# A change to a kernel

A Trainium2 kernel in raw Bass. Each change is traced through the code before it is run; then its result is given, and at the end why.

## The reference

~~~python
import numpy as np
import jax
import jax.numpy as jnp
def _softmax(x, axis=-1):
    return jax.nn.softmax(x, axis=axis)
def _gelu(x):
    return jax.nn.gelu(x, approximate=True)
def _silu(x):
    return jax.nn.silu(x)
def _sigmoid(x):
    return jax.nn.sigmoid(x)
def _layernorm(x, axis=-1, eps=1e-05):
    m = jnp.mean(x, axis=axis, keepdims=True)
    v = jnp.var(x, axis=axis, keepdims=True)
    return (x - m) / jnp.sqrt(v + eps)
def _scatter_add(tgt, idx, src, axis=0):
    return tgt.at[idx].add(src)
def _segment_sum(src, seg, n):
    return jax.ops.segment_sum(src, seg, n)
kernel_name = 'mk_adaln_d1_jaxref_r4_66eb12'
def setup_inputs(seed: int=0):
    np.random.seed(seed)
    _w = jnp.asarray
    def _L0_attn_setup():
        import jax, jax.numpy as jnp
        import numpy as np
        D_MODEL = 256
        N_HEADS = 16
        TOP_FACTOR = 5
        key = jax.random.key(seed)
        ks = jax.random.split(key, 9)
        B, L, D = (2, 1024, D_MODEL)
        s = 0.02
        return {'x': jax.random.normal(ks[0], (B, L, D), dtype=jnp.float32), 'Wq': jax.random.normal(ks[1], (D, D), dtype=jnp.float32) * s, 'bq': jnp.zeros((D,), dtype=jnp.float32), 'Wk': jax.random.normal(ks[2], (D, D), dtype=jnp.float32) * s, 'bk': jnp.zeros((D,), dtype=jnp.float32), 'Wv': jax.random.normal(ks[3], (D, D), dtype=jnp.float32) * s, 'bv': jnp.zeros((D,), dtype=jnp.float32), 'Wo': jax.random.normal(ks[4], (D, D), dtype=jnp.float32) * s, 'bo': jnp.zeros((D,), dtype=jnp.float32)}
    _L0_attn_in = _L0_attn_setup()
    def _L0_ffn_setup():
        import jax, jax.numpy as jnp
        import numpy as np
        H, F, E, TOPK = (256, 1024, 8, 2)
        B, S = (4, 256)
        key = jax.random.key(seed)
        ks = jax.random.split(key, 7)
        s_h = 1.0 / np.sqrt(H)
        s_f = 1.0 / np.sqrt(F)
        return {'x': jax.random.normal(ks[0], (B, S, H), dtype=jnp.float32), 'router_w': jax.random.uniform(ks[1], (H, E), jnp.float32, -s_h, s_h), 'router_b': jax.random.uniform(ks[2], (E,), jnp.float32, -s_h, s_h), 'w1': jax.random.uniform(ks[3], (E, H, F), jnp.float32, -s_h, s_h), 'b1': jax.random.uniform(ks[4], (E, F), jnp.float32, -s_h, s_h), 'w2': jax.random.uniform(ks[5], (E, F, H), jnp.float32, -s_f, s_f), 'b2': jax.random.uniform(ks[6], (E, H), jnp.float32, -s_f, s_f)}
    _L0_ffn_in = _L0_ffn_setup()
    _L0_c = _w((lambda *s: np.random.randn(*s).astype(np.float32) * 0.05)(2, 256))
    _L0_wmod = _w((lambda *s: np.random.randn(*s).astype(np.float32) * 0.05)(256, 6 * 256) * 256 ** (-0.5))
    _d = {'L0_attn_x': _L0_attn_in['x'], 'L0_attn_Wq': _L0_attn_in['Wq'], 'L0_attn_bq': _L0_attn_in['bq'], 'L0_attn_Wk': _L0_attn_in['Wk'], 'L0_attn_bk': _L0_attn_in['bk'], 'L0_attn_Wv': _L0_attn_in['Wv'], 'L0_attn_bv': _L0_attn_in['bv'], 'L0_attn_Wo': _L0_attn_in['Wo'], 'L0_attn_bo': _L0_attn_in['bo'], 'L0_ffn_router_w': _L0_ffn_in['router_w'], 'L0_ffn_router_b': _L0_ffn_in['router_b'], 'L0_ffn_w1': _L0_ffn_in['w1'], 'L0_ffn_b1': _L0_ffn_in['b1'], 'L0_ffn_w2': _L0_ffn_in['w2'], 'L0_ffn_b2': _L0_ffn_in['b2'], 'L0_c': _L0_c, 'L0_wmod': _L0_wmod}
    _x0 = _d['L0_attn_x']
    _d['L0_attn_x'] = jax.random.normal(jax.random.fold_in(jax.random.key(seed), 1), (2, 2048, 256), dtype=_x0.dtype)
    del _x0
    return _d
def reference(L0_attn_x, L0_attn_Wq, L0_attn_bq, L0_attn_Wk, L0_attn_bk, L0_attn_Wv, L0_attn_bv, L0_attn_Wo, L0_attn_bo, L0_ffn_router_w, L0_ffn_router_b, L0_ffn_w1, L0_ffn_b1, L0_ffn_w2, L0_ffn_b2, L0_c, L0_wmod):
    def _L0_attn_ref(x, Wq, bq, Wk, bk, Wv, bv, Wo, bo):
        import jax, jax.numpy as jnp
        import numpy as np
        D_MODEL = 256
        N_HEADS = 16
        TOP_FACTOR = 5
        B, L, D = x.shape
        H = N_HEADS
        hd = D // H
        BH = B * H
        top_u = max(1, L // TOP_FACTOR)
        def proj(W, b):
            y = x @ W.T + b
            return y.reshape(B, L, H, hd).transpose(0, 2, 1, 3).reshape(BH, L, hd)
        Q = proj(Wq, bq)
        K = proj(Wk, bk)
        V = proj(Wv, bv)
        query_norms = jnp.linalg.norm(Q, axis=2)
        _, top_idx = jax.lax.top_k(query_norms, top_u)
        Q_sel = jnp.take_along_axis(Q, top_idx[:, :, None], axis=1)
        scale = 1.0 / hd ** 0.5
        scores = jnp.einsum('bud,bld->bul', Q_sel, K) * scale
        attn = jax.nn.softmax(scores, axis=-1)
        out_sel = jnp.einsum('bul,bld->bud', attn, V)
        out_full = jnp.zeros((BH, L, hd), dtype=x.dtype)
        out_full = out_full.at[jnp.arange(BH)[:, None], top_idx].set(out_sel)
        out = out_full.reshape(B, H, L, hd).transpose(0, 2, 1, 3).reshape(B, L, D)
        return out @ Wo.T + bo
    def _L0_ffn_ref(x, router_w, router_b, w1, b1, w2, b2):
        import jax, jax.numpy as jnp
        import numpy as np
        H, F, E, TOPK = (256, 1024, 8, 2)
        B, S = (4, 256)
        bsz, seq, hid = x.shape
        xf = x.reshape(-1, hid)
        T = xf.shape[0]
        logits = xf @ router_w + router_b
        probs = jax.nn.softmax(logits, axis=-1)
        topk_w, topk_i = jax.lax.top_k(probs, TOPK)
        topk_w = topk_w / jnp.sum(topk_w, axis=-1, keepdims=True)
        gates = jnp.zeros((T, E), dtype=x.dtype)
        gates = gates.at[jnp.arange(T)[:, None], topk_i].set(topk_w)
        h = jax.nn.relu(jnp.einsum('th,ehf->tef', xf, w1) + b1)
        y = jnp.einsum('tef,efh->teh', h, w2) + b2
        out = jnp.einsum('te,teh->th', gates, y)
        return out.reshape(bsz, seq, hid)
    x = L0_attn_x
    mod = (_silu(L0_c) @ L0_wmod).reshape(L0_c.shape[0], 6, 1, -1)
    sa, ca, ga, sb, cb, gb = (mod[:, 0], mod[:, 1], mod[:, 2], mod[:, 3], mod[:, 4], mod[:, 5])
    ga = (2 * (ga >= 0) - 1) * jnp.maximum(jnp.abs(ga), 0.25)
    gb = (2 * (gb >= 0) - 1) * jnp.maximum(jnp.abs(gb), 0.25)
    h = _layernorm(x, axis=-1) * (1 + ca) + sa
    x = x + ga * _L0_attn_ref(h, L0_attn_Wq, L0_attn_bq, L0_attn_Wk, L0_attn_bk, L0_attn_Wv, L0_attn_bv, L0_attn_Wo, L0_attn_bo)
    h = _layernorm(x, axis=-1) * (1 + cb) + sb
    x = x + gb * _L0_ffn_ref(h, L0_ffn_router_w, L0_ffn_router_b, L0_ffn_w1, L0_ffn_b1, L0_ffn_w2, L0_ffn_b2)
    return x
_drawn_inputs = setup_inputs
def setup_inputs(seed=0):
    import zlib
    import numpy as np
    out = dict(_drawn_inputs(seed))
    spreads = {'L0_attn_bq': (0.0, 0.8),
     'L0_attn_bk': (0.0, 2.0),
     'L0_attn_bv': (0.0, 0.8),
     'L0_attn_bo': (0.0, 0.321)}
    factors = {'L0_attn_Wq': 8.0,
     'L0_attn_Wk': 8.0,
     'L0_attn_Wv': 8.0,
     'L0_attn_Wo': 8.0,
     'L0_ffn_router_b': 6.604,
     'L0_ffn_b1': 26.458,
     'L0_ffn_b2': 8.0}
    for name, (base, spread) in spreads.items():
        noise = np.random.default_rng([zlib.crc32(name.encode()), seed]).standard_normal(out[name].shape)
        drawn = base * np.exp(spread * noise) if base else spread * noise
        out[name] = jnp.asarray(drawn.astype(out[name].dtype))
    for name, factor in factors.items():
        out[name] = (out[name] * factor).astype(out[name].dtype)
    return out
~~~

## The kernel

This version passes the check below. Parts that the changes do not touch are left out, as marked.

~~~python
from contextlib import ExitStack
import concourse.bass as bass
from concourse import mybir
F32 = mybir.dt.float32
BF16 = mybir.dt.bfloat16
F16 = mybir.dt.float16
I32 = mybir.dt.int32
U32 = mybir.dt.uint32
ALU = mybir.AluOpType
ACT = mybir.ActivationFunctionType
AX = mybir.AxisListType.X
P = 128
B, L, D = 2, 2048, 256
# ... lines 14 to 17 left out
NT = B * TPB
KD = D // P
# ... lines 20 to 34 left out
E, F, TOPK = 8, 1024, 2
FB = F // P
MT = 256
SUB = MT // P
# ... lines 39 to 45 stand in the diff
        return
    eng.wait_ge(sem, value)
def places(nc, own, block):
# ... lines 49 to 52 left out
    def sem(name):
        sems.append(nc.alloc_semaphore(f"{block}_{name}"))
        return sems[-1]
    own.callback(clear)
    return (lambda name, shape, dt: own.enter_context(nc.sbuf_tensor(f"{block}_{name}", shape, dt)),
            lambda name, shape, dt: own.enter_context(nc.psum_tensor(f"{block}_{name}", shape, dt)),
            sem)
def pipeline(eng, stages, trips=NT):
# ... lines 61 to 79 left out
    def __init__(self, eng, sem, base=0):
        self.eng, self.sem, self.base, self.n = eng, sem, base, 0
# ... lines 82 to 85 left out
def setup_block(nc, ctx, io, cst):
    with ExitStack() as own:
        sb, ps, sem = places(nc, own, "setup")
# ... lines 89 to 111 left out
        with nc.Block() as block:
            @block.sync
            def _(sp):
                with nc.allow_non_contiguous_dma(reason="512 elements of the conditioning vector"):
                    for k in range(KD):
                        sp.dma_start(c_in[:, k * B:(k + 1) * B], io["c"][:, k * P:(k + 1) * P].rearrange("b p -> p b")).then_inc(c_here, 16)
                sp.dma_start(wmod[:, :, 0:2 * D], wv[:, :, 0:2 * D]).then_inc(scale_here, 16)
                sp.dma_start(x[:, 0:4, :], xv[:, 0:4, :]).then_inc(cst["x_here"][0], 16)
                sp.dma_start(wmod[:, :, 2 * D:6 * D], wv[:, :, 2 * D:6 * D]).then_inc(cst["rows_here"], 16)
                for i in range(1, 8):
                    sp.dma_start(x[:, 4 * i:4 * i + 4, :], xv[:, 4 * i:4 * i + 4, :]).then_inc(cst["x_here"][i], 16)
            @block.scalar
            def _(act):
                for i, w in enumerate(("Wq", "Wv", "Wk")):
                    act.dma_start(wnat[:, i, :, :], io[w].rearrange("(m p) i -> p m i", p=P)).then_inc(w_here[i], 16)
                for i, b in enumerate(("bq", "bv")):
                    act.dma_start(bias[:, i * D:(i + 1) * D], io[b].rearrange("(a n) -> a n", a=1).broadcast_to([P, D])).then_inc(bias_here, 16)
                with nc.allow_non_contiguous_dma(reason="256 elements of the bias of K"):
                    act.dma_start(bkt[:, :], io["bk"].rearrange("(k p) -> p k", p=P)).then_inc(bias_here, 16)
                act.wait_ge(c_here, 16 * KD)
                act.activation(c_exp[:, :], c_in[:, :], ACT.Exp, scale=-1.0).then_inc(exp_done, 1)
                for i in range(3):
                    act.wait_ge(wt_ps, i + 1)
                    act.activation(wt[:, :, i * D:(i + 1) * D], p_w[i][:, :].rearrange("p (k n) -> p k n", k=KD), ACT.Copy).then_inc(wt_done, 1)
            @block.gpsimd
            def _(pool):
                pool.memset(cst["zero"][:, :], 0.0)
                step = Chain(pool, g_step)
                pool.memset(cst["eps"][:, :], EPS).then_inc(const_done, 1)
                step(pool.memset(cst["ident"][:, :], 0.0))
                pool.affine_select(out=cst["ident"][:, :], in_=cst["ident"][:, :], compare_op=ALU.not_equal, fill=1.0,
                                   base=0, pattern=[[-1, P]], channel_multiplier=1).then_inc(const_done, 1)
                step(pool.memset(cst["identb"][:, :], 0.0))
                pool.affine_select(out=cst["identb"][:, :], in_=cst["identb"][:, :], compare_op=ALU.not_equal, fill=1.0,
                                   base=0, pattern=[[-1, P]], channel_multiplier=1).then_inc(const_done, 1)
            @block.tensor
            def _(pe):
# ... lines 149 to 175 left out
            def _(dve):
# ... lines 177 to 199 left out
def project_block(nc, ctx, io, cst):
    with ExitStack() as own:
        sb, ps, sem = places(nc, own, "project")
# ... lines 203 to 225 left out
        h_done, h_ps, ht_done = sem("h_done"), sem("h_ps"), sem("ht_done")
        qv_ps, y_done, v_done, part0_done, sq_done = sem("qv_ps"), sem("y_done"), sem("v_done"), sem("part0_done"), sem("sq_done")
# ... lines 228 to 240 left out
        with nc.Block() as block:
            @block.sync
            def _(sp):
                def save_q(t):
                    sp.wait_ge(part2_done, t + 1)
                    sp.dma_start(q3v[t], q3[t % 8][:, :, :, :].rearrange("p h r d -> p (h r d)")).then_inc(q_saved[t % 8], 16)
                def save_k(j):
                    b, l0 = divmod(j * 512, L)
                    for oc in range(KD):
                        sp.wait_ge(kpart2_done, KD * j + oc + 1)
                        for r in range(PARTS):
                            n0 = b * H + oc * (P // HD)
                            sp.dma_start(io["k3_d"][n0:n0 + P // HD, r, :, l0:l0 + 512], k3[j % 2][oc][:, r, :]).then_inc(k_saved[j % 2], 16)
                unrolled([None, None, None, None, None, None, None, None, save_q, None, None, last_of_block(save_k)])
                for i in range(8):
                    sp.wait_ge(q_saved[i], 16 * NT // 8)
                for i in range(2):
                    sp.wait_ge(k_saved[i], 16 * KD * PARTS * NB // 2)
            @block.vector
            def _(dve):
                def stats(j):
                    dve.wait_ge(cst["x_here"][j], 16)
# ... lines 263 to 304 left out
            def _(pool):
# ... lines 306 to 326 left out
            def _(act):
# ... lines 328 to 365 left out
            def _(pe):
# ... lines 367 to 396 left out
def select_block(nc, ctx, io, cst):
    with ExitStack() as own:
        sb, ps, sem = places(nc, own, "select")
# ... lines 400 to 418 left out
        before = sb("before", [P, P], F16)
# ... lines 420 to 445 left out
        with nc.Block() as block:
            @block.sync
            def _(sp):
                for c in range(CLEARS):
                    sp.dma_start(attn[c], cst["zero"][:, 0:W].unsqueeze(1).broadcast_to([P, NT // CLEARS, W])).then_inc(cleared, 16)
                sp.dma_start(io["mod_d"], cst["mod"][:, :, :]).then_inc(mod_saved, 16)
                sp.dma_start(io["q3_d"][B * L * H:, :], cst["zero"][:, 0:HELD * HD // 2].bitcast(BF16)).then_inc(mod_saved, 16)
                sp.wait_ge(mod_saved, 32)
                sp.wait_ge(cleared, 16 * CLEARS)
            @block.gpsimd
            def _(pool):
# ... lines 457 to 484 left out
            def _(pe):
# ... lines 486 to 488 left out
                                     cst["ident"][:, :], start=True, stop=True, tile_position=(0, N * s))
# ... lines 490 to 513 left out
            def _(dve):
# ... lines 515 to 593 left out
def attend_block(nc, ctx, io, cst):
    with ExitStack() as own:
        sb, ps, sem = places(nc, own, "attend")
# ... lines 597 to 637 left out
        def steps(eng, run):
            for c in range(U):
                run(c, c)
            with eng.Fori(1, N // U - 1) as i:
                for c in range(U):
                    run(U * i + c, c)
            for c in range(U):
                run(N - U + c, c)
        def has(n):
            return not isinstance(n, int) or 0 <= n < N
        with nc.Block() as block:
            @block.sync
            def _(sp):
                def load_k(n, u):
                    wait(sp, b_ps, TPB * (n - U + 1))
                    rows = io["k3_d"][bass.ds(n, 1)].rearrange("a r d l -> (a r d) l")
                    for at, count in STACK_K:
                        sp.dma_start(kt[u][at * HD:(at + count) * HD, :], rows[0:count * HD, :]).then_inc(k_here[u], 16)
                steps(sp, load_k)
            @block.gpsimd
            def _(pool):
# ... lines 659 to 710 left out
            def _(dve):
# ... lines 712 to 765 left out
            def _(act):
                def queries(n, u):
                    act.wait_ge(q_ps, n + 1)
                    wait(act, b_ps, TPB * (n - U + 1))
                    act.activation(qt[u][0:KR, 0:TOP], q_bank[0:KR, 0:TOP], ACT.Copy).then_inc(q_done, 1)
                def max_rows(n, u):
                    act.wait_ge(mrow_ps, n + 1)
                    act.activation(qt[u][KR:KR + 3, 0:TOP], p_mb[KR:KR + 3, 0:TOP], ACT.Copy).then_inc(mrow_done, 1)
# ... lines 774 to 777 left out
                def products(n):
                    act.wait_ge(pv_ps, GRP * (n + 1))
                    wait(act, out_ps, n)
                    act.activation(pvs[:, :], p_o[:, 0:TOP], ACT.Copy).then_inc(pvs_done, 1)
# ... lines 782 to 796 left out
            def _(pe):
# ... lines 798 to 907 left out
                steps(pe, run)
                values(N - 1, U - 1, GRP - 1)
                results(N - 1, U - 1)
def route_block(nc, ctx, io, cst):
    with ExitStack() as own:
        logit = own.enter_context(nc.sbuf_tensor("logit", [P, NT, E], F32))
        tiles = ExitStack()
# ... lines 915 to 920 stand in the diff
        rw = sb("rw", [P, KD, E], F32)
        rb = sb("rb", [P, E], F32)
# ... lines 923 to 940 left out
        row = lambda b, j: mod[:, bass.ds(b, 1), j * D:(j + 1) * D].rearrange("p a d -> p (a d)")
# ... lines 942 to 945 left out
        at_ps, at_done, y_ps, xb_done, x2_done, x2_saved = sem("at_ps"), sem("at_done"), sem("y_ps"), sem("xb_done"), sem("x2_done"), [sem(f"x2_saved{i}") for i in range(4)]
        mv_done, sd_done, xn_done, h2_done, h2_ps, h2t_done = sem("mv_done"), sem("sd_done"), sem("xn_done"), sem("h2_done"), sem("h2_ps"), sem("h2t_done")
        stats_turn = sem("stats_turn")
        l_ps, l_done, g_step, whi_done, wlo_done = sem("l_ps"), sem("l_done"), sem("g_step"), sem("whi_done"), sem("wlo_done")
        wt_ps, wt_done, res_step, norm_step = sem("wt_ps"), sem("wt_done"), sem("res_step"), sem("norm_step")
# ... lines 951 to 957 stand in the diff
        def piece(c):
            return wraw[c][:, :] if c < 2 else wraw[c][:, :].rearrange("p (b n) -> p b n", n=D)
        def wpart(e, c, part):
            if c < 2:
                return cst["w1"][:, bass.ds(e, 1), c, part, :].rearrange("p a f -> p (a f)")
            return cst["w2"][:, bass.ds(e, 1), (c - 2) * FB // 2:(c - 1) * FB // 2, part, :].rearrange("p a b n -> p (a b) n")
        with nc.Block() as block:
            @block.sync
            def _(sp):
# ... lines 967 to 974 left out
                def load(t, c):
                    wait(sp, at_ps, t - 3)
                    sp.dma_start(ain[c][:, :], attn[bass.ds(t, 1)].rearrange("a p d -> (a p) d")).then_inc(ain_here[c], 16)
                    wait(sp, x2_done, t - 3)
                    sp.dma_start(xin[c][:, :], xv[bass.ds(t, 1)].rearrange("a p d -> (a p) d")).then_inc(xin_here[c], 16)
                    e = t // 4
                    wait(sp, wlo_done, t - 3)
                    if c < 2:
                        src = w1v[:, bass.ds(e, 1), c, :]
                        dst = wraw[c][:, :].rearrange("p (a f) -> p a f", a=1)
                    else:
                        src = w2v[:, bass.ds(e, 1), c - 2, :, :].rearrange("p a b n -> p (a b) n")
                        dst = wraw[c][:, :].rearrange("p (b n) -> p b n", n=D)
                    sp.dma_start(dst, src).then_inc(w_here[c], 16)
                def save(t, c):
# ... lines 990 to 997 stand in the diff
                sp.wait_ge(spare_saved, 16 * SUB)
                for c in range(4):
                    sp.wait_ge(h2_saved[c], 16 * NT // 4)
                    sp.wait_ge(x2_saved[c], 16 * NT // 4)
            @block.tensor
            def _(pe):
                pe.wait_ge(const_here, 16 * (6 + E))
                for k in range(KD):
                    for m in range(KD):
                        pe.transpose(p_t[0][:, k * D + m * P:k * D + (m + 1) * P], wo[:, m, k * P:(k + 1) * P], cst["ident"][:, :])
                pe.transpose(p_t[1][:, 0:E * FB], b1n[:, :], cst["ident"][0:E * FB, 0:E * FB]).then_inc(wt_ps, 1)
                pe.wait_ge(wt_done, 1 + B)
                def turn(t, c):
                    pe.wait_ge(ain_here[c], 16 * (t // 4 + 1))
                    wait(pe, at_done, t - 1)
                    for k in range(KD):
                        last = pe.transpose(p_t[c % 2][:, k * P:(k + 1) * P], ain[c][:, k * P:(k + 1) * P], cst["ident"][:, :])
                    last.then_inc(at_ps, 1)
                def project(t, c):
# ... lines 1017 to 1020 left out
                    last.then_inc(y_ps, 1)
                def turn_h(t, c):
                    pe.wait_ge(h2_done, t + 1)
# ... lines 1024 to 1035 left out
            def _(act):
                act.wait_ge(wt_ps, 1)
                act.activation(cst["b1t"][:, :], p_t[1][:, 0:E * FB], ACT.Copy).then_inc(wt_done, 1)
                def copy_at(t, c):
                    act.wait_ge(at_ps, t + 1)
                    wait(act, y_ps, t - 1)
                    act.activation(at[c % 2][:, :], p_t[c % 2][:, 0:D], ACT.Copy).then_inc(at_done, 1)
                    act.wait_ge(w_here[c], 16 * (t // 4 + 1))
                    e = t // 4
                    act.activation(wpart(e, c, 0), piece(c), ACT.Copy, scale=WSCALE).then_inc(whi_done, 1)
                def deviation(t, c):
# ... lines 1047 to 1053 stand in the diff
                pipeline(act, [copy_at, None, deviation, None, None, copy_h])
            @block.gpsimd
            def _(pool):
# ... lines 1057 to 1060 left out
                def bias(t, c):
                    pool.wait_ge(xin_here[c], 16 * (t // 4 + 1))
                    pool.tensor_tensor(xin[c][:, :], xin[c][:, :], boga[:, bass.ds(t // TPB, 1), :].rearrange("p a d -> p (a d)"), ALU.add).then_inc(xb_done, 1)
# ... lines 1064 to 1070 stand in the diff
                pipeline(pool, [bias, None, None, None, modulate])
            @block.vector
            def _(dve):
# ... lines 1074 to 1078 left out
                def residual(t, c):
                    one = Chain(dve, res_step, t)
                    dve.wait_ge(y_ps, t + 1)
# ... lines 1082 to 1087 left out
                    dve.sem_inc(stats_turn, 1)
                    dve.bn_aggr(mv[c][:, :], st[:, :]).then_inc(mv_done, 1)
                def cut(t, c):
                    dve.wait_ge(whi_done, t + 1)
                    dve.scalar_tensor_tensor(out=wpart(t // 4, c, 1), in0=piece(c), scalar=WSCALE, in1=wpart(t // 4, c, 0),
                                             op0=ALU.mult, op1=ALU.subtract).then_inc(wlo_done, 1)
                def normal(t, c):
                    one = Chain(dve, norm_step, t)
                    dve.wait_ge(sd_done, t + 1)
# ... lines 1097 to 1106 stand in the diff
            SH = [P, NT, E]
            rev, w, l2, posn = sb("rev", SH, F32), sb("w", SH, F32), sb("l2", SH, F32), sb("posn", SH, F32)
# ... lines 1109 to 1111 left out
            both = sb("both", SH, BF16)
            upper, full = sb("upper", [P, P], BF16), sb("full", [P, P], BF16)
            keep, te, incl, excl = (sb(x_, [P, E, NT], F32) for x_ in ("keepf", "te", "incl", "excl"))
            ci = sb("ci", [P, E], I32)
# ... lines 1116 to 1131 left out
            hot_done, id_ps, gate_done, gate_saved = sem("hot_done"), sem("id_ps"), sem("gate_done"), sem("gate_saved")
            gate = sb("gate", [P, NT, TOPK], F32)
            pm = ps("p_rank", [P, 512], F32)
            const_done, g_step, v_step, both_done = sem("const_done"), sem("g_step"), sem("v_step"), sem("both_done")
# ... lines 1136 to 1145 left out
            with nc.Block() as block:
                @block.gpsimd
                def _(pool):
                    step = Chain(pool, g_step)
                    pool.iota(rev[:, :, :], [[0, NT], [-1, E]], base=E, channel_multiplier=0, allow_small_or_imprecise_dtypes=True)
                    pool.iota(jt[:, :, :], [[1, TILES], [0, E]], base=0, channel_multiplier=0, allow_small_or_imprecise_dtypes=True)
                    pool.iota(ramp[:, :], [[1, P]], base=0, channel_multiplier=0, allow_small_or_imprecise_dtypes=True)
                    pool.iota(idle[:, :].rearrange("p (t s) -> p t s", s=SUB), [[0, TILES], [P, SUB]], base=ROWS, channel_multiplier=1, allow_small_or_imprecise_dtypes=True)
                    pool.iota(code[:, :, :, 0], [[0, NT], [0, TOPK]], base=0, channel_multiplier=1, allow_small_or_imprecise_dtypes=True)
                    pool.iota(code[:, :, :, 1], [[1, NT], [NT, TOPK]], base=1, channel_multiplier=0, allow_small_or_imprecise_dtypes=True)
                    pool.memset(full[:, :], 1.0)
                    pool.memset(onesE[:, :], 1.0)
                    step(pool.memset(keep[:, :, :], 1.0))
                    step(pool.memset(keep[:, :, 0], 0.0))
                    step(pool.memset(upper[:, :], 0.0))
                    pool.affine_select(out=upper[:, :], in_=upper[:, :], compare_op=ALU.is_ge, fill=1.0, base=0,
                                       pattern=[[-1, P]], channel_multiplier=1).then_inc(const_done, 1)
                @block.sync
# ... lines 1164 to 1170 stand in the diff
                    act.wait_ge(dl_done, 1)
                    act.activation(ex[:, :], dl[:, :], ACT.Exp).then_inc(ex_done, 1)
                @block.tensor
                def _(pe):
                    pe.wait_ge(const_done, 1)
                    pe.wait_ge(both_done, 1)
                    flat = both[:, :, :].rearrange("p t e -> p (t e)")
                    pe.matmul(pm[:, 0:NT * E], upper[:, :], flat, start=True, stop=True)
                    pe.matmul(pm[:, NT * E:2 * NT * E], full[:, :], flat, start=True, stop=True).then_inc(rank_ps, 1)
                    def place(t, c):
                        pe.wait_ge(hot_done, t + 1)
                        first, final = isinstance(t, int) and t == 0, isinstance(t, int) and t == NT - 1
                        for k in range(TOPK):
                            last = pe.matmul(p_id[:, 0:2 * COLS], lane1[c][:, k, :], col1[c][:, k, :],
                                             start=(first and k == 0), stop=(final and k == TOPK - 1))
                        last.then_inc(id_ps, 1)
                    quads(pe, place)
                @block.vector
                def _(dve):
# ... lines 1190 to 1202 left out
                    dve.tensor_tensor(both[:, :, :], oh[0][:, :, :], oh[1][:, :, :], ALU.add).then_inc(both_done, 1)
                    dve.tensor_tensor(dl[:, :], m[1][:, :], m[0][:, :], ALU.subtract).then_inc(dl_done, 1)
# ... lines 1205 to 1228 left out
                    dve.reciprocal(gate[:, :, 0], slot[:, :]).then_inc(gate_done, 1)
                    dve.wait_ge(gate_done, 1)
                    dve.tensor_tensor(gate[:, :, 1], ex[:, :], gate[:, :, 0], ALU.mult).then_inc(gate_done, 1)
# ... lines 1232 to 1245 left out
                    pick = cst["pick"]
# ... lines 1247 to 1252 left out
                    step(dve.tensor_scalar(cst["batch"][:, 0, :], gef[:, :], float(L), None, ALU.is_lt))
# ... lines 1254 to 1259 left out
                    step(dve.tensor_scalar(cst["expert"][:, :], et[:, :], float(E - 1), None, ALU.min))
def expert_block(nc, ctx, io, cst):
# ... lines 1262 to 1270 stand in the diff
        ys = [sb(f"ys{i}", [P, SUB, D], F32) for i in range(2)]
        both = [sb(f"both{i}", [P, SUB, TOPK], F32) for i in range(2)]
# ... lines 1273 to 1284 stand in the diff
        take_done, turn = sem("take_done"), sem("turn")
        both_done, gate_done, gbp_done, gbr_done, sum_done = sem("both_done"), sem("gate_done"), sem("gbp_done"), sem("gbr_done"), sem("sum_done")
        gb = lambda b: cst["mod2"][:, b, 3 * D:4 * D]
        def expert_of(eng, j):
            return eng.value_load(cst["expert"][0:1, bass.ds(j, 1)], min_val=0, max_val=E - 1)
        def steps(eng, body):
            for j in range(3):
                body(j, j % 2)
            with eng.Fori(1, TILES // 2 - 1) as i:
                body(2 * i + 1, 1)
                body(2 * i + 2, 0)
            for j in (TILES - 2, TILES - 1):
                body(j, j % 2)
        def has(j):
# ... lines 1299 to 1309 stand in the diff
                        pool.indirect_dma_start(out=xs[u][:, s, :], out_offset=None, in_=io["h2_d"],
                                                in_offset=bass.IndirectOffsetOnAxis(ap=take[u][:, s:s + 1], axis=0)).then_inc(x_here[u], 16)
                def scatter(j, u):
                    pool.wait_ge(y_done, SUB * (j + 1))
                    wait(pool, y_saved[1 - u], 16 * SUB * ((j + u) // 2))
                    pool.sem_inc(turn, 1)
                    for s in range(SUB):
                        pool.indirect_dma_start(out=io["acc_d"], out_offset=bass.IndirectOffsetOnAxis(ap=drop[u][:, s:s + 1], axis=0),
# ... lines 1318 to 1320 left out
                def body(j, u):
                    if has(j + 2):
                        gather(j + 2, u)
                    if has(j - 1):
                        scatter(j - 1, 1 - u)
                steps(pool, body)
                scatter(TILES - 1, 0)
                pool.wait_ge(y_saved[0], 16 * SUB * ((TILES + 1) // 2))
# ... lines 1329 to 1353 stand in the diff
                    s, half = divmod(g, 2)
                    if half == 0:
                        wait(pe, y_done, SUB * j + s - SUB + 1)
                        if s == 0:
                            pe.wait_ge(hlo_done, G * (j + 1))
                    for f in range(half * FB // 2, (half + 1) * FB // 2):
                        for n, (hp, part) in enumerate(((hhi, 0), (hhi, 1), (hlo, 0))):
                            w = cst["w2"][:, bass.ds(e, 1), f, part, :].rearrange("p a n -> p (a n)")
# ... lines 1362 to 1368 stand in the diff
                    for g in range(G):
# ... lines 1370 to 1387 stand in the diff
                        act.wait_ge(h_ps, G * j + g + 1)
                        wait(act, hlo_done, G * j + g - 1)
# ... lines 1390 to 1403 stand in the diff
            @block.vector
            def _(dve):
                def finish(j, u, s):
                    e = expert_of(dve, j)
                    dve.wait_ge(y_ps, SUB * j + s + 1)
                    if s == 0:
                        wait(dve, y_saved[u], 16 * SUB * ((j - u) // 2))
                        dve.tensor_copy(drop[u][:, :], cst["drop"][:, bass.ds(SUB * j, SUB)])
                    b2 = row_of(cst["b2"][:, bass.ds(e, 1), :], D)
                    dve.scalar_tensor_tensor(out=ys[u][:, s, :], in0=p_2[s][:, 0:D], scalar=1.0 / WSCALE, in1=b2, op0=ALU.mult, op1=ALU.add).then_inc(sum_done, 1)
                    dve.wait_ge(gbp_done, SUB * j + s + 1)
                    wait(dve, y_done, SUB * (j - 1) + s + 1)
                    dve.scalar_tensor_tensor(out=gbr[s][:, :], in0=gb(0), scalar=cst["batch"][:, 0, bass.ds(SUB * j + s, 1)], in1=gbp[s][:, :], op0=ALU.mult, op1=ALU.add).then_inc(gbr_done, 1)
                    dve.wait_ge(sum_done, SUB * j + s + 1)
                    dve.wait_ge(gbr_done, SUB * j + s + 1)
                    dve.scalar_tensor_tensor(out=ys[u][:, s, :], in0=ys[u][:, s, :], scalar=gate[u][:, s:s + 1], in1=gbr[s][:, :], op0=ALU.mult, op1=ALU.mult).then_inc(y_done, 1)
# ... lines 1420 to 1431 stand in the diff
                def body(j, u):
                    if has(j + 2):
                        rows_of(j + 2, u)
                    for g in range(G):
                        dve.wait_ge(relu_done, FB * j + 2 * g + 2)
                        wait(dve, y_ps, SUB * (j - 1))
# ... lines 1438 to 1452 stand in the diff
                finish(TILES - 1, 0, 1)
def copy_block(nc, ctx, io, cst):
    with ExitStack() as own:
        sb, ps, sem = places(nc, own, "copy")
# ... lines 1457 to 1460 left out
        with nc.Block() as block:
            @block.sync
            def _(sp):
                for c in range(0, PIECES, 2):
                    sp.dma_start(out[c], acc[c]).then_inc(copied[0], 16)
                sp.wait_ge(copied[0], 16 * PIECES // 2)
            @block.scalar
            def _(act):
                for c in range(1, PIECES, 2):
                    act.dma_start(out[c], acc[c]).then_inc(copied[1], 16)
                act.wait_ge(copied[1], 16 * PIECES // 2)
def build_program(nc, io):
    with ExitStack() as ctx:
# ... lines 1474 to 1480 stand in the diff
        cst = dict(ident=sb("ident", [P, P], F32), identb=sb("identb", [P, P], BF16), eps=sb("eps", [P, 1], F32))
        with ExitStack() as att:
            sb = lambda name, shape, dt: att.enter_context(nc.sbuf_tensor(name, shape, dt))[:]
            cst.update(idx=sb("idx", [P, N, QT - 1], U32), tidx=sb("tidx", [P, N // 4], U32), zero=sb("zero", [P, B * L * D // (P * NT)], F32))
            with ExitStack() as pre:
                sb = lambda name, shape, dt: pre.enter_context(nc.sbuf_tensor(name, shape, dt))[:]
                _, _, sem = places(nc, pre, "load")
                cst.update(x_here=[sem(f"x_here{i}") for i in range(NT // 4)], rows_here=sem("rows_here"))
# ... lines 1489 to 1496 left out
        sb = lambda name, shape, dt: ctx.enter_context(nc.sbuf_tensor(name, shape, dt))[:]
        cst.update(mod2=sb("mod2", [P, B, 4 * D], F32), b1t=sb("b1t", [P, E * FB], F32), b2=sb("b2", [P, E, D], F32),
                   take=sb("take", [P, COLS], U32), drop=sb("drop", [P, COLS], U32), pick=sb("pick", [P, COLS, TOPK], F32), batch=sb("batch", [P, B, COLS], F32), expert=sb("expert", [P, TILES], I32),
                   w1=sb("w1", [P, E, KD, 2, F], F16), w2=sb("w2", [P, E, FB, 2, D], F16))
# ... lines 1501 to 1512 left out
    arrays, io = {}, {}
# ... lines 1514 to 1516 left out
        io[short] = nc.dram_tensor(f"in_{name}", a.shape, mybir.dt.from_np(a.dtype), kind="ExternalInput").ap()
# ... lines 1518 to 1521 left out
~~~

## The check

Each version is built for the chip and then run in the instruction-level simulator with its race detector on. The run must end, and the outputs must be finite and agree with the reference within bounds. A version can fail by a data race, a semaphore race, a deadlock, NaN or inf, wrong values, a read of memory that it has not written, or a refusal by the build. The simulator fills memory that was never written with NaN and refuses most reads of bytes that still belong to an earlier tile.

## Change 1, to the kernel above

~~~diff
--- before.py
+++ after.py
@@ -39,7 +39,8 @@
 TILES = NT * P * TOPK // MT + E - 1
 COLS = TILES * SUB
 ROWS = B * L
-HW = D + TOPK
+HX = 2 * D
+HW = HX + 2 * TOPK
 WSCALE = 256.0
 def wait(eng, sem, value):
     if isinstance(value, int) and value <= 0:
@@ -915,6 +916,8 @@
         sb, ps, sem = places(nc, tiles, "route")
         WCH = 1024
         h2 = [sb(f"h2{i}", [P, D], F32) for i in range(4)]
+        h16 = [sb(f"h16{i}", [P, 2, D], F16) for i in range(4)]
+        hi_done, lo_done = sem("hi_done"), sem("lo_done")
         wraw = [sb(f"wraw{i}", [P, WCH], F32) for i in range(4)]
         wo = sb("wo", [P, KD, D], F32)
         wot = sb("wot", [P, B, KD, D], F32)
@@ -951,7 +954,7 @@
         attn = io["attn_d"][0:B * L * H, :].rearrange("(t p h) d -> t p (h d)", p=P, h=H)
         xv = io["x"].rearrange("b (t p) d -> (b t) p d", p=P)
         x2v = io["acc_d"][0:ROWS, :].rearrange("(t p) d -> t p d", p=P)
-        h2v = io["h2_d"].rearrange("(t p) w -> t p w", p=P)[:, :, 0:D]
+        h2v = io["h2_d"].rearrange("(t p) w -> t p w", p=P)[:, :, 0:HX]
         h2_saved, spare_saved = [sem(f"h2_saved{i}") for i in range(4)], sem("spare_saved")
         w1v = io["w1"].rearrange("e (k p) f -> p e k f", p=P)
         w2v = io["w2"].rearrange("e (s b p) n -> p e s b n", p=P, s=2)
@@ -990,8 +993,8 @@
                     sp.wait_ge(x2_done, t + 1)
                     sp.dma_start(x2v[bass.ds(t, 1)].rearrange("a p d -> (a p) d"), x2[c][:, :]).then_inc(x2_saved[c], 16)
                 def save_h(t, c):
-                    sp.wait_ge(h2_done, t + 1)
-                    sp.dma_start(h2v[bass.ds(t, 1)].rearrange("a p d -> (a p) d"), h2[c][:, :]).then_inc(h2_saved[c], 16)
+                    sp.wait_ge(lo_done, t + 1)
+                    sp.dma_start(h2v[bass.ds(t, 1)].rearrange("a p d -> (a p) d"), h16[c][:, :, :].rearrange("p a d -> p (a d)")).then_inc(h2_saved[c], 16)
                 pipeline(sp, [load, None, None, None, save, None, None, save_h])
                 for s in range(SUB):
                     sp.dma_start(io["acc_d"][ROWS + s * P:ROWS + (s + 1) * P, :], bo[:, :]).then_inc(spare_saved, 16)
@@ -1047,7 +1050,12 @@
                     act.wait_ge(mv_done, t + 1)
                     wait(act, xn_done, t - 1)
                     act.activation(sd[c % 2][:, :], mv[c][:, 1:2], ACT.Sqrt, bias=cst["eps"][:, 0:1]).then_inc(sd_done, 1)
+                def high_part(t, c):
+                    act.wait_ge(h2_done, t + 1)
+                    wait(act, h2_saved[c], 16 * (t // 4))
+                    act.activation(h16[c][:, 0, :], h2[c][:, :], ACT.Copy).then_inc(hi_done, 1)
                 def copy_h(t, c):
+                    high_part(t, c)
                     act.wait_ge(h2_ps, t + 1)
                     wait(act, l_ps, t - 1)
                     act.activation(h2t[c % 2][:, :], p_h[c % 2][:, 0:D], ACT.Copy).then_inc(h2t_done, 1)
@@ -1064,7 +1072,7 @@
                 def modulate(t, c):
                     pool.wait_ge(xn_done, t + 1)
                     one = Chain(pool, g_step, 2 + t)
-                    wait(pool, h2_saved[c], 16 * (t // 4))
+                    wait(pool, lo_done, t - 3)
                     wait(pool, h2_ps, t - 3)
                     one(pool.tensor_tensor(xn[c % 2][:, :], xn[c % 2][:, :], row(t // TPB, 2), ALU.mult))
                     pool.tensor_tensor(h2[c][:, :], xn[c % 2][:, :], row(t // TPB, 1), ALU.add).then_inc(h2_done, 1)
@@ -1097,10 +1105,13 @@
                     wait(dve, h2_done, t - 1)
                     one(dve.reciprocal(rstd[c % 2][:, :], sd[c % 2][:, :]))
                     dve.tensor_scalar(xn[c % 2][:, :], x2[c][:, :], mv[c][:, 0:1], rstd[c % 2][:, 0:1], ALU.subtract, ALU.mult).then_inc(xn_done, 1)
+                def rest_part(t, c):
+                    dve.wait_ge(hi_done, t + 1)
+                    dve.tensor_tensor(h16[c][:, 1, :], h2[c][:, :], h16[c][:, 0, :], ALU.subtract).then_inc(lo_done, 1)
                 def add_rb(t, c):
                     dve.wait_ge(l_ps, t + 1)
                     dve.tensor_tensor(logit[:, bass.ds(t, 1), :].rearrange("p a e -> p (a e)"), p_l[c % 2][:, 0:E], rb[:, :], ALU.add).then_inc(l_done, 1)
-                pipeline(dve, [None, cut, residual, normal, None, None, None, add_rb])
+                pipeline(dve, [None, cut, residual, normal, None, None, rest_part, add_rb])
         tiles.close()
         with ExitStack() as mine:
             sb, ps, sem = places(nc, mine, "slots")
@@ -1164,7 +1175,7 @@
                 def _(sp):
                     sp.wait_ge(gate_done, 2)
                     with nc.allow_non_contiguous_dma(reason="two gates for each row"):
-                        sp.dma_start(io["h2_d"].rearrange("(t p) w -> p t w", p=P)[:, :, D:HW], gate[:, :, :]).then_inc(gate_saved, 16)
+                        sp.dma_start(io["h2_d"].rearrange("(t p) w -> p t w", p=P)[:, :, HX:HW], gate[:, :, :].bitcast(F16)).then_inc(gate_saved, 16)
                     sp.wait_ge(gate_saved, 16)
                 @block.scalar
                 def _(act):
@@ -1262,9 +1273,8 @@
     with ExitStack() as own:
         sb, ps, sem = places(nc, own, "expert")
         XB = 2
-        xs = [sb(f"xs{i}", [P, SUB, HW], F32) for i in range(XB)]
-        xhi = [sb(f"xhi{i}", [P, KD, MT], F16) for i in range(2)]
-        xlo = [sb(f"xlo{i}", [P, KD, MT], F16) for i in range(2)]
+        xs = [sb(f"xs{i}", [P, SUB, HW], F16) for i in range(XB)]
+        xt = [sb(f"xt{i}", [P, 2, KD, MT], F16) for i in range(2)]
         hr = [sb(f"hr{i}", [P, 2, MT], F32) for i in range(2)]
         hhi = [sb(f"hhi{i}", [P, FB, MT], F16) for i in range(2)]
         hlo = [sb(f"hlo{i}", [P, FB, MT], F16) for i in range(2)]
@@ -1273,12 +1283,12 @@
         gate = [sb(f"gate{i}", [P, SUB], F32) for i in range(2)]
         gbp = [sb(f"gbp{i}", [P, D], F32) for i in range(SUB)]
         gbr = [sb(f"gbr{i}", [P, D], F32) for i in range(SUB)]
-        p_x = ps("p_x", [P, KD, MT], F32)
         p_1 = [ps(f"p_1{i}", [P, 2, MT], F32) for i in range(4)]
         p_2 = [ps(f"p_2{i}", [P, 512], F32) for i in range(2)]
         x_here, y_saved = [sem(f"x_here{i}") for i in range(XB)], [sem(f"y_saved{i}") for i in range(2)]
-        x_ps, xhi_done, xlo_done, h_ps, relu_done, hhi_done, hlo_done, y_ps, y_done = (
-            sem("x_ps"), sem("xhi_done"), sem("xlo_done"), sem("h_ps"), sem("relu_done"), sem("hhi_done"), sem("hlo_done"), sem("y_ps"), sem("y_done"))
+        xt_here, x_turn = [sem(f"xt_here{i}") for i in range(2)], sem("x_turn")
+        h_ps, relu_done, hhi_done, hlo_done, y_ps, y_done = (
+            sem("h_ps"), sem("relu_done"), sem("hhi_done"), sem("hlo_done"), sem("y_ps"), sem("y_done"))
         G = FB // 2
         take = [sb(f"take{i}", [P, SUB], U32) for i in range(2)]
         drop = [sb(f"drop{i}", [P, SUB], U32) for i in range(2)]
@@ -1299,11 +1309,21 @@
             return not isinstance(j, int) or 0 <= j < TILES
         assert TILES % 2 == 1
         with nc.Block() as block:
+            @block.sync
+            def _(sp):
+                def turn(j, u):
+                    sp.wait_ge(x_here[u], 16 * SUB * ((j - u) // 2 + 1))
+                    sp.sem_inc(x_turn, 1)
+                    wait(sp, h_ps, G * (j - 1))
+                    sp.sem_inc(x_turn, 1)
+                    for s in range(SUB):
+                        sp.dma_start_transpose(xt[u][:, :, :, s * P:(s + 1) * P].rearrange("p a k n -> p (a k) n"), xs[u][:, s, 0:HX]).then_inc(xt_here[u], 16)
+                steps(sp, turn)
             @block.gpsimd
             def _(pool):
                 def gather(j, u):
                     pool.wait_ge(take_done, j + 1)
-                    wait(pool, x_ps, j - 1)
+                    wait(pool, xt_here[u], 16 * SUB * ((j - u) // 2))
                     wait(pool, both_done, j - 1)
                     pool.sem_inc(turn, 1)
                     for s in range(SUB):
@@ -1329,25 +1349,17 @@
                 pool.wait_ge(y_saved[1], 16 * SUB * (TILES // 2))
             @block.tensor
             def _(pe):
-                def turn(j, u):
-                    pe.wait_ge(x_here[u], 16 * SUB * ((j - u) // 2 + 1))
-                    wait(pe, xhi_done, j)
-                    wait(pe, xlo_done, j)
-                    for s in range(SUB):
-                        for k in range(KD):
-                            last = pe.transpose(p_x[:, k, s * P:(s + 1) * P], xs[u][:, s, k * P:(k + 1) * P], cst["ident"][:, :])
-                    last.then_inc(x_ps, 1)
                 def hidden(j, u, g, e):
                     if g == 0:
-                        pe.wait_ge(xlo_done, j + 1)
+                        pe.wait_ge(xt_here[u], 16 * SUB * ((j - u) // 2 + 1))
                     wait(pe, relu_done, FB * (j - 1) + 2 * (g + 1))
                     for f in range(2):
                         c0 = (2 * g + f) * P
                         n = 0
-                        for part, xp in ((0, xhi), (0, xlo), (1, xhi)):
+                        for part, xpart in ((0, 0), (0, 1), (1, 0)):
                             for k in range(KD):
                                 w = cst["w1"][:, bass.ds(e, 1), k, part, c0:c0 + P].rearrange("p a f -> p (a f)")
-                                last = pe.matmul(p_1[g][:, f, :], w, xp[u][:, k, :], start=(n == 0), stop=(n == 3 * KD - 1))
+                                last = pe.matmul(p_1[g][:, f, :], w, xt[u][:, xpart, k, :], start=(n == 0), stop=(n == 3 * KD - 1))
                                 n += 1
                     last.then_inc(h_ps, 1)
                 def output(j, u, g, e):
@@ -1362,7 +1374,6 @@
                             last = pe.matmul(p_2[s][:, 0:D], hp[u][:, f, s * P:(s + 1) * P], w, start=(f == 0 and n == 0), stop=(f == FB - 1 and n == 2))
                     if half == 1:
                         last.then_inc(y_ps, 1)
-                turn(0, 0)
                 def body(j, u):
                     e = expert_of(pe, j)
                     before = expert_of(pe, j - 1) if has(j - 1) else None
@@ -1370,18 +1381,12 @@
                         hidden(j, u, g, e)
                         if has(j - 1):
                             output(j - 1, 1 - u, g, before)
-                        if g == 1 and has(j + 1):
-                            turn(j + 1, 1 - u)
                 steps(pe, body)
                 last_e = expert_of(pe, TILES - 1)
                 for g in range(G):
                     output(TILES - 1, 0, g, last_e)
             @block.scalar
             def _(act):
-                def high(j, u):
-                    act.wait_ge(x_ps, j + 1)
-                    wait(act, h_ps, G * (j - 1))
-                    act.activation(xhi[u][:, :, :], p_x[:, :, :], ACT.Copy).then_inc(xhi_done, 1)
                 def body(j, u):
                     e = expert_of(act, j)
                     for g in range(G):
@@ -1390,14 +1395,11 @@
                         for f in range(2):
                             act.activation(hr[g % 2][:, f, :], p_1[g][:, f, :], ACT.Relu, bias=cst["b1t"][:, bass.ds(e * FB + 2 * g + f, 1)],
                                            scale=1.0 / WSCALE).then_inc(relu_done, 1)
-                        if g == 1 and has(j + 1):
-                            high(j + 1, 1 - u)
                         if has(j - 1) and g < SUB:
                             late(j - 1, g)
                 def late(j, s):
                     wait(act, gbr_done, SUB * (j - 1) + s + 1)
                     act.activation(gbp[s][:, :], gb(1), ACT.Copy, scale=cst["batch"][:, 1, bass.ds(SUB * j + s, 1)]).then_inc(gbp_done, 1)
-                high(0, 0)
                 steps(act, body)
                 for s in range(SUB):
                     late(TILES - 1, s)
@@ -1420,12 +1422,9 @@
                 def rows_of(j, u):
                     wait(dve, x_here[u], 16 * SUB * ((j - u) // 2))
                     dve.tensor_copy(take[u][:, :], cst["take"][:, bass.ds(SUB * j, SUB)]).then_inc(take_done, 1)
-                def low(j, u):
-                    dve.wait_ge(xhi_done, j + 1)
-                    dve.tensor_tensor(xlo[u][:, :, :], p_x[:, :, :], xhi[u][:, :, :], ALU.subtract).then_inc(xlo_done, 1)
                 def gates(j, u):
-                    dve.wait_ge(xlo_done, j + 1)
-                    dve.tensor_tensor(both[u][:, :, :], xs[u][:, :, D:HW], cst["pick"][:, bass.ds(SUB * j, SUB), :], ALU.mult).then_inc(both_done, 1)
+                    dve.wait_ge(x_here[u], 16 * SUB * ((j - u) // 2 + 1))
+                    dve.tensor_tensor(both[u][:, :, :], xs[u][:, :, HX:HW].bitcast(F32), cst["pick"][:, bass.ds(SUB * j, SUB), :], ALU.mult).then_inc(both_done, 1)
                     dve.wait_ge(both_done, j + 1)
                     wait(dve, y_done, SUB * (j - 1))
                     dve.tensor_reduce(gate[u][:, :], both[u][:, :, :], AX, ALU.add).then_inc(gate_done, 1)
@@ -1438,15 +1437,12 @@
                         dve.tensor_copy(hhi[u][:, 2 * g:2 * g + 2, :], hr[g % 2][:, :, :]).then_inc(hhi_done, 1)
                         dve.wait_ge(hhi_done, G * j + g + 1)
                         dve.tensor_tensor(hlo[u][:, 2 * g:2 * g + 2, :], hr[g % 2][:, :, :], hhi[u][:, 2 * g:2 * g + 2, :], ALU.subtract).then_inc(hlo_done, 1)
-                        if g == 1 and has(j + 1):
-                            low(j + 1, 1 - u)
                         if has(j - 1) and g >= 2:
                             finish(j - 1, 1 - u, g - 2)
                     if has(j + 1):
                         gates(j + 1, 1 - u)
                 rows_of(0, 0)
                 rows_of(1, 1)
-                low(0, 0)
                 gates(0, 0)
                 steps(dve, body)
                 finish(TILES - 1, 0, 0)
@@ -1474,7 +1470,7 @@
         sb = lambda name, shape, dt: ctx.enter_context(nc.sbuf_tensor(name, shape, dt))[:]
         io["attn_d"] = nc.dram_tensor("attn_d", (B * L * H + P, HD), F32).ap()
         io["acc_d"] = nc.dram_tensor("acc_d", (ROWS + SUB * P, D), F32).ap()
-        io["h2_d"] = nc.dram_tensor("h2_d", (B * L, HW), F32).ap()
+        io["h2_d"] = nc.dram_tensor("h2_d", (B * L, HW), F16).ap()
         io["mod_d"] = nc.dram_tensor("mod_d", (P, B, 6 * D), F32).ap()
         io["q3_d"] = nc.dram_tensor("q3_d", (B * L * H + P, HELD * HD), BF16).ap()
         io["k3_d"] = nc.dram_tensor("k3_d", (N, PARTS, HD, L), BF16).ap()
~~~

### Trace

1. Hunks in order.
   - `HX = 512`, `HW = 516`: the row is now counted in F16.
   - Route gains `h16[4]` and the semaphores `hi_done` and `lo_done`.
   - `h2v` is cut to `0:HX`. `save_h` stores `h16` after `lo_done`.
   - ACT gains `high_part` in front of `copy_h`. Pool `modulate` waits on `lo_done` in place of `h2_saved`. DVE gains `rest_part` at stage 6.
   - The gate store is bitcast to F16.
   - Expert: `xs` becomes F16, `xt` replaces `xhi`/`xlo`, and `p_x` with its semaphores goes. An SP stream of DMA transposes appears, and `gather`, `hidden` and `gates` get new waits. `turn`, `high` and `low` are removed.
   - `h2_d` becomes F16.

2. Sizes. NT = 32, TILES = 39, G = 4, SUB = 2. `xs` was 2·2·258·4 = 4128 B and is 2·2·516·2 = 4128 B. `xhi`+`xlo` held 4096 B and `xt` holds 2·2048 = 4096 B. PSUM drops a bank. Route alone grows, by 4·1024 = 4096 B. Its resident part is about 151.5 KB: `w1` and `w2` 65536 B each, `mod2` and `b2` 8192 B each, and small tiles. Several route allocations are left out, so the total cannot be formed. This stays a small open risk.

3. Can slot `h16[c]` be overwritten early? At t=0 `high_part` skips the `h2_saved` wait, as the value is 0. At t=4 it waits `h2_saved[0] >= 16`, the store of row tile 0. That store waited for `lo_done >= 1`, so DVE's use of the slot is over too. At t=31 it waits `h2_saved[3] >= 112`, seven stores. DVE's half follows `hi_done`, so it inherits this order. The save of t cannot be issued before `high_part(t)` passed its wait, so no later increment can meet it. Closed by `wait(act, h2_saved[c], 16 * (t // 4))`.

4. Can pool overwrite `h2[c]` too soon? Its readers are PE (`turn_h`), ACT (`high_part`) and DVE (`rest_part`). For t=4, `lo_done >= 1` covers DVE and, through `hi_done`, ACT. `h2_ps >= 1` covers PE. The store no longer reads `h2`.

5. Do the new route waits close a cycle? The body of `pipeline` is left out; the stage lists place stage k of t at step t+k. DVE `rest_part(t)` at step t+6 needs ACT step t+5. That step also holds `deviation(t+3)`, which needs DVE `residual(t+3)` at step t+5, an earlier step. `high_part(t)` needs SP's `save_h(t-4)`, SP step t+3, which needs `rest_part(t-4)` at DVE step t+2. SP's `load(t+3)` in that step waits only for `at_ps`, `x2_done` and `wlo_done` at t. Pool `modulate(t)` at step t+4 needs DVE step t+2. Every edge of the new waits points backwards. The last saves drain in the tail, as SP's list has eight stages.

6. Row layout: `h16` is [P, 2, 256], so column = a·256 + k·128 + p. The transpose input `xs[u][:, s, 0:HX]` is [128, 512]. The output view "p a k n -> p (a k) n" has strides 512 and 256 elements, which merge to step 256, count 4. Block a·2+k lands at `xt[u][:, a, k, s*128...]`, partition p. PE reads `xt[u][:, xpart, k, :]` against w1 chunk k, with parts (hi·Whi, lo·Whi, hi·Wlo). That matches the removed triples. Rounding is as before: F16 copy, then F16 remainder.

7. Is the transpose legal? The Trainium skill's DMA page ("DMA: Bandwidth & Descriptors") asks for HWDGE, an SBUF destination, 2-byte dtype and a partition count that is a multiple of 16. SP, `xt`, F16 and 128 meet these. The same table says SBUF is 32-byte aligned. Destination offsets are s·256 B, good if the base is aligned. The source for s=1 starts 1032 B into `xs`, which is 8 past a multiple of 32. Whether the rule binds the source, or the builder tests it, is not said. This remains a risk of refusal, not a proven one.

8. Two transposing streams at once? That page warns of silent corruption between streams. Only SP issues transposes; none of pool's indirect DMAs transposes. One stream, so the warning is not met.

9. Expert handshakes, by hand.
   - Tile 0: `gather(0)` waits `take_done >= 1`. Its first call lies in left-out lines, and the diff leaves it alone. SP `turn(0)` waits `x_here[0] >= 32`, skips `h_ps`, and issues two transposes. PE `hidden` at g=0 waits `xt_here[0] >= 32`, which only both transposes landing can reach.
   - Tile 2: `gather(2)` waits `xt_here[0] >= 32` and `both_done >= 1`, so both readers of `xs[0]` are done. `turn(2)` waits `x_here[0] >= 64` and `h_ps >= 4`, so hidden(0) has stopped reading `xt[0]`.
   - Tile 38, slot 0: `x_here[0] >= 640`, `h_ps >= 148`, `xt_here[0] >= 640`. Slot 0 has 20 tiles of 32, giving 640.

10. Semaphore races there: can tile j+2 add to `x_here[u]` before SP and DVE pass their waits for j? The gather of j+2 needs both `xt_here` and `both_done` of j, so no. Can `xt_here` move on under PE's wait? `turn(j+2)` needs `h_ps` of j. Pool's own wait precedes the gather that `turn(j+2)` needs. `x_turn` has no waiter. The local function `turn` lives only in SP's body, so pool still sees the semaphore `turn`.

11. Deadlock in expert: DVE's `gates(j+1)` at the end of body j needs gather(j+1), issued in pool body j-1 before `scatter(j-2)`. That needs the transpose of j-1 and gates(j-1), both earlier. `turn(j+1)` needs hidden(j-1). Removed waits: every `x_ps`, `xhi_done` and `xlo_done` wait in the diff goes with its producer. `gates` reads `xs` after `x_here`, the direct writer.

12. Gates: `gate.bitcast(F16)` is [P, 32, 4], stored to columns 512:516. The read `xs[:, :, 512:516].bitcast(F32)` has row step 516/2 = 258 and starts at byte 1024 (+1032), both multiples of 4. It yields [P, 2, 2], matching `pick`. So all 516 columns are written before the gather: 512 by route, 4 by slots. The low halves of fp32 gates, seen as F16, can have an all-ones exponent. A DMA without a cast moves bytes, and no engine computes on them as F16. A finiteness test on the DMA itself would trip; the printed lines do not show one.

13. Weighing: ordering, layout and counts all close. The riskiest new access is the SP transpose of `xs` into `xt`. It is closed by `wait(sp, h_ps, G * (j - 1))`, and by `wait(pool, xt_here[u], ...)` before the next gather. What remains is the unaligned source at s=1 (refusal), gate bits carried as F16 (NaN on the way), and route space, none certain. The forecast is a pass.

Verdict before the run: it passes the check (chance of passing: 66 in 100).

### Result

The version produced NaN or inf.

~~~text
NonfiniteError: slots_gate has 256 nan elements, 1.5625%
~~~

## Trying a fix

Step 12 named it: 256 / 0.015625 = 16384 = 128·32·4, the elements of `gate[:, :, :].bitcast(F16)`, whose fp32 low halves read as F16 NaN. The gather from an F16 `h2_d` would meet the same bits, so rows need F32 words end to end.

~~~diff
--- before.py
+++ after.py
@@ -40,6 +40,6 @@
 COLS = TILES * SUB
 ROWS = B * L
-HX = 2 * D
-HW = HX + 2 * TOPK
+HX = D
+HW = HX + TOPK
 WSCALE = 256.0
 def wait(eng, sem, value):
@@ -995,5 +995,5 @@
                 def save_h(t, c):
                     sp.wait_ge(lo_done, t + 1)
-                    sp.dma_start(h2v[bass.ds(t, 1)].rearrange("a p d -> (a p) d"), h16[c][:, :, :].rearrange("p a d -> p (a d)")).then_inc(h2_saved[c], 16)
+                    sp.dma_start(h2v[bass.ds(t, 1)].rearrange("a p d -> (a p) d"), h16[c][:, :, :].rearrange("p a d -> p (a d)").bitcast(F32)).then_inc(h2_saved[c], 16)
                 pipeline(sp, [load, None, None, None, save, None, None, save_h])
                 for s in range(SUB):
@@ -1176,5 +1176,5 @@
                     sp.wait_ge(gate_done, 2)
                     with nc.allow_non_contiguous_dma(reason="two gates for each row"):
-                        sp.dma_start(io["h2_d"].rearrange("(t p) w -> p t w", p=P)[:, :, HX:HW], gate[:, :, :].bitcast(F16)).then_inc(gate_saved, 16)
+                        sp.dma_start(io["h2_d"].rearrange("(t p) w -> p t w", p=P)[:, :, HX:HW], gate[:, :, :]).then_inc(gate_saved, 16)
                     sp.wait_ge(gate_saved, 16)
                 @block.scalar
@@ -1274,5 +1274,5 @@
         sb, ps, sem = places(nc, own, "expert")
         XB = 2
-        xs = [sb(f"xs{i}", [P, SUB, HW], F16) for i in range(XB)]
+        xs = [sb(f"xs{i}", [P, SUB, HW], F32) for i in range(XB)]
         xt = [sb(f"xt{i}", [P, 2, KD, MT], F16) for i in range(2)]
         hr = [sb(f"hr{i}", [P, 2, MT], F32) for i in range(2)]
@@ -1318,5 +1318,5 @@
                     sp.sem_inc(x_turn, 1)
                     for s in range(SUB):
-                        sp.dma_start_transpose(xt[u][:, :, :, s * P:(s + 1) * P].rearrange("p a k n -> p (a k) n"), xs[u][:, s, 0:HX]).then_inc(xt_here[u], 16)
+                        sp.dma_start_transpose(xt[u][:, :, :, s * P:(s + 1) * P].rearrange("p a k n -> p (a k) n"), xs[u][:, s, 0:HX].bitcast(F16)).then_inc(xt_here[u], 16)
                 steps(sp, turn)
             @block.gpsimd
@@ -1425,5 +1425,5 @@
                 def gates(j, u):
                     dve.wait_ge(x_here[u], 16 * SUB * ((j - u) // 2 + 1))
-                    dve.tensor_tensor(both[u][:, :, :], xs[u][:, :, HX:HW].bitcast(F32), cst["pick"][:, bass.ds(SUB * j, SUB), :], ALU.mult).then_inc(both_done, 1)
+                    dve.tensor_tensor(both[u][:, :, :], xs[u][:, :, HX:HW], cst["pick"][:, bass.ds(SUB * j, SUB), :], ALU.mult).then_inc(both_done, 1)
                     dve.wait_ge(both_done, j + 1)
                     wait(dve, y_done, SUB * (j - 1))
@@ -1471,5 +1471,5 @@
         io["attn_d"] = nc.dram_tensor("attn_d", (B * L * H + P, HD), F32).ap()
         io["acc_d"] = nc.dram_tensor("acc_d", (ROWS + SUB * P, D), F32).ap()
-        io["h2_d"] = nc.dram_tensor("h2_d", (B * L, HW), F16).ap()
+        io["h2_d"] = nc.dram_tensor("h2_d", (B * L, HW), F32).ap()
         io["mod_d"] = nc.dram_tensor("mod_d", (P, B, 6 * D), F32).ap()
         io["q3_d"] = nc.dram_tensor("q3_d", (B * L * H + P, HELD * HD), BF16).ap()
~~~

The gate store and the gather now carry F32 words. A pair of finite F16 values is never an F32 NaN, since an all-ones F32 exponent needs an all-ones F16 exponent in the upper half. Rows stay 1032 bytes, so space and counts do not move. The new risk is the `bitcast(F16)` source of the transpose. The expert block, with its transposes, had not run before the stop, and a second fault may show there. A pass is more likely than not. Chance of passing: 77 in 100.

The patched version passed the check.

The run confirms that F32 views of the same bytes pass, with the transpose source bitcast to F16; it was not run on a chip. This only quiets the check, gives up no overlap and keeps change 1. "whose fp32 low halves read as F16 NaN" holds for 256 of 8192 low halves. "rows need F32 words end to end" is unproven: no run tested the `xs` hunk alone.

## Why change 1 failed

This simulator tests a DMA's source for NaN in its view's dtype, even when the DMA only copies. The rule is inferred: the message names `slots_gate` with a count and share that fit the 16384 elements of the F16 view, which only the gate store uses, and the F32 view passed. Before the change the gates were stored as F32, so their finite values passed.

A chip run would not be harmed by the F16 view. The Trainium skill's DMA page makes memcpy the default and a cast a matter of differing dtypes; here both sides are F16. Not run on a chip.

The trace in hindsight. Step 12 reached the mechanism and set it aside: "A finiteness test on the DMA itself would trip; the printed lines do not show one." The check as printed lists NaN or inf among the failures without limiting them to what an engine computes, so a copy's operand was not excluded.

The step also stopped at "can have an all-ones exponent" without counting. `gate` holds 128·32·2 = 8192 words, and if the mantissa bits are spread evenly, one low half in 32 makes about 256 NaNs. Given such a test, failure was practically certain, so step 13's "none certain" ranked it too low. Step 13 also named the wrong access as the riskiest: the run stopped at the gate store, not at the SP transpose.

The other open risks did not materialise. The 1032-byte source offset of step 7 is the same in the patched version, as is the route growth of step 2; both were built and simulated. That leaves the chip's alignment rule for the transpose source unsettled. The counts in steps 3, 9 and 12 recount correctly.

To carry over. When a change packs fp32 words into a half-precision buffer by bitcast, check every copy's dtype view: fp32 low halves read as F16 give NaN patterns at about one in 32, and this simulator reports them even on a plain DMA, while an F32 view carries the same bits unremarked as long as the gates and the F16 pairs are finite.
